# Graph convolution, gated mixture of experts, GraphSAGE and grouped expert layer

A Trainium2 kernel in raw Bass, and a series of changes to it. Each change is traced through the code, then its result is given.

The kernel streams weight slabs through four slots: SP loads `raw[slot]`, ACT rounds it into `w_hi[slot]`, and `w_lo[slot]` receives the remainder, from DVE for every slab but the first. PE multiplies each weight matrix as three products of high and low parts, accumulating in PSUM banks named `gate_ps`, `up_ps`, `misc` and `y`. For each expert pair PE computes gate and up, ACT applies Silu, DVE multiplies by up and, for every pair but pair 0, by the routing weight that `pair_spread` puts into `misc`, and `pair_out` adds the product of the result and the pair's output weights to `y`. ACT, DVE and PE each run an unrolled start, a `Fori` loop of four pairs a trip, and an unrolled tail. Counting semaphores order everything; a wait names the pair or slab number, so it is right only while the n-th increment belongs to the n-th item.

## The inputs

The reference program's inputs, by name, type and shape:

~~~text
x: float32 [256, 512]
src: int32 [8192]
dst: int32 [8192]
L0_gnn_weight: float32 [512, 512]
L0_gnn_bias: float32 [512]
L0_ffn_g_w: float32 [64, 512]
L0_ffn_gate_bias: float32 [64]
L0_ffn_w1: float32 [66, 512, 64]
L0_ffn_w2: float32 [66, 64, 512]
L0_ffn_w3: float32 [66, 512, 64]
L1_gnn_W_l: float32 [512, 512]
L1_gnn_W_r: float32 [512, 512]
L1_gnn_b: float32 [512]
L1_ffn_ln_scale: float32 [512]
L1_ffn_ln_bias: float32 [512]
L1_ffn_shared_in_w: float32 [2048, 512]
L1_ffn_shared_out_w: float32 [512, 1024]
L1_ffn_shared_out_b: float32 [512]
L1_ffn_expert_in_w: float32 [2048, 512]
L1_ffn_expert_out_weight: float32 [8, 512, 1024]
L1_ffn_expert_out_bias: float32 [8, 512]
L1_ffn_group_gate_w: float32 [2, 512]
L1_ffn_expert_gate_w: float32 [8, 512]
L1_ffn_group_bias: float32 [2]
L1_ffn_expert_bias: float32 [8]
~~~

## The kernel

This version passes the check below. Parts that the changes do not touch are left out, as marked.

~~~python
from contextlib import ExitStack
import concourse.bass as bass
from concourse import mybir
F32 = mybir.dt.float32
F32R = mybir.dt.float32r
BF16 = mybir.dt.bfloat16
I32 = mybir.dt.int32
U32 = mybir.dt.uint32
ALU = mybir.AluOpType
ACT = mybir.ActivationFunctionType
AX = mybir.AxisListType
P = 128
TOKENS, FEATURES, EDGES = 256, 512, 8192
TILES = TOKENS // P
CHUNKS = FEATURES // P
EDGE_COLS = EDGES // P
LN_EPS = 1e-5
EXPERTS, TOP_K, PAIRS, ROUTED_PAIRS = 64, 6, 33, 32
UNITS, HIDDEN_CHUNKS, EXPERTS1, GROUPS = 16, 8, 8, 2
GATES1 = EXPERTS1 + GROUPS
SLOTS = 4
SLAB_W = 2048
PAIR_W = 1536
UNIT_W = 1024
GCN_SLAB = 0
PAIR_SLAB = 1
SAGE_R_SLAB = PAIR_SLAB + PAIRS
SAGE_L_SLAB = SAGE_R_SLAB + 1
IN_SLAB = SAGE_L_SLAB + 1
IN_SLABS = UNITS // 2
OUT_SLAB = IN_SLAB + IN_SLABS
OUT_SLABS = 2 + 2 * EXPERTS1
SLABS = OUT_SLAB + OUT_SLABS
HOT_COLS, HOT_BUFS = 4, 4
HOT_GROUPS = EDGE_COLS // HOT_COLS
HOT_ROUNDS = HOT_GROUPS // HOT_BUFS
LOOP_FIRST, LOOP_ROUNDS = 3, 6
LOOP_END = LOOP_FIRST + LOOP_ROUNDS * SLOTS
BIG = 1e30
def slab_width(s):
    return PAIR_W if PAIR_SLAB <= s < SAGE_R_SLAB else SLAB_W
def used_value(s):
    return s + 1 if s < IN_SLAB else s + 1 - IN_SLABS
def build(nc, x_in, src_in, dst_in, gcn_w_in, gcn_b_in, pairs_in, gates_in, gate_bias_in,
          sage_r_in, sage_l_in, sage_b_in, ln_scale_in, ln_bias_in, units_in, outs_in, out_bias_in,
          gate1_bias_in, out):
    with ExitStack() as ctx:
        def sb(name, shape, dt=F32):
            return ctx.enter_context(nc.sbuf_tensor(name, shape, dt))
        def sem(name):
            return ctx.enter_context(nc.semaphore(name))
        raw = [sb(f"raw{i}", [P, SLAB_W]) for i in range(SLOTS)]
# ... lines 53 to 58 left out
        sage_b = sb("sage_b", [P, FEATURES])
        gate_bias = sb("gate_bias", [P, EXPERTS])
        gate1_bias = sb("gate1_bias", [P, GATES1])
        out_bias = sb("out_bias", [EXPERTS1 + 1, FEATURES])
# ... lines 63 to 128 left out
        bank = [ctx.enter_context(nc.psum_tensor(f"bank{i}", [P, 512], F32)) for i in range(8)]
# ... lines 130 to 165 left out
        def tile_of(a, t):
            return a[:, :, t * P:(t + 1) * P]
        def low_wait(eng, s):
            eng.wait_ge(lo_done, s)
        @block.sync
        def _(sp):
            def load(slot, source, width):
                sp.dma_start(raw[slot][:, 0:width], source).then_inc(raw_in[slot], 16)
            sp.dma_start(edges_i[:, 0, :], src_in.rearrange("(p j) -> p j", p=P)).then_inc(edges_in, 16)
            sp.dma_start(edges_i[:, 1, :], dst_in.rearrange("(p j) -> p j", p=P)).then_inc(edges_in, 16)
# ... lines 176 to 218 left out
        def _(pool):
            chain = [0]
            def link(ins):
                chain[0] += 1
                ins.then_inc(pool_chain, 1)
                pool.wait_ge(pool_chain, chain[0])
# ... lines 225 to 231 left out
            def inverse_roots(n):
                for t in range(TILES):
                    pool.wait_ge(var_ready, TILES * (n - 1) + t + 1)
                    nc.gpsimd.tensor_tensor(rstd[:, t:t + 1], var_eps[:, t:t + 1], minus_half[:, t:t + 1],
                                            ALU.pow).then_inc(rstd_ready, 1)
            inverse_roots(1)
            pool.wait_ge(hi_done, GCN_SLAB + 1)
            nc.gpsimd.tensor_tensor(w_lo[0][:], raw[0][:], w_hi[0][:].bitcast(F32), ALU.subtract).then_inc(gcn_lo_done, 1)
            nc.gpsimd.tensor_copy(iota_f[:], iota_i[:, 0:EXPERTS]).then_inc(pool_const, 1)
            link(nc.gpsimd.memset(diag[:], 0.0))
            nc.gpsimd.affine_select(out=diag[:], in_=diag[:], compare_op=ALU.not_equal, fill=1.0, base=0,
# ... lines 243 to 264 left out
        def _(act):
            act.dma_start(gcn_b[:], gcn_b_in.partition_broadcast(P)).then_inc(consts_in, 16)
            act.wait_ge(pad_done, 1)
            act.dma_start(gates[:, :, 0:EXPERTS + GATES1], gates_in).then_inc(consts_in, 16)
            act.dma_start(gate_bias[:], gate_bias_in.partition_broadcast(P)).then_inc(consts_in, 16)
            act.dma_start(sage_b[:], sage_b_in.partition_broadcast(P)).then_inc(consts_in, 16)
            act.dma_start(gate1_bias[:], gate1_bias_in.partition_broadcast(P)).then_inc(consts_in, 16)
            act.dma_start(out_bias[:], out_bias_in).then_inc(consts_in, 16)
            def high(s, slot, width, used=None):
                act.wait_ge(raw_in[slot], (s - slot) * (16 // SLOTS) + 16)
                if used is not None:
                    act.wait_ge(slab_used, used)
                nc.scalar.activation(w_hi[slot][:, 0:width], raw[slot][:, 0:width], ACT.Copy).then_inc(hi_done, 1)
            def split_transposed(n):
                for t in range(TILES):
                    act.wait_ge(transposed, TILES * n + t + 1)
                    nc.scalar.activation(tile_of(zT_hi, t), misc[t][:].rearrange("p (c n) -> p c n", c=CHUNKS),
                                         ACT.Copy).then_inc(zT_hi_done, 1)
            def copy_logits(n):
                act.wait_ge(logitsT_ready, n)
                nc.scalar.activation(logitsT[:], misc[1][:, 0:TOKENS], ACT.Copy).then_inc(logitsT_copied, 1)
            high(0, 0, SLAB_W)
            split_transposed(0)
            act.wait_ge(consts_in, 16 * 6)
            nc.scalar.activation(gates_hi[:], gates[:], ACT.Copy).then_inc(gates_hi_done, 1)
            high(PAIR_SLAB, PAIR_SLAB, PAIR_W)
            for t in range(TILES):
                act.wait_ge(hot_used, HOT_GROUPS)
                nc.scalar.activation(count_t[:, t, :], gate_ps[t][:, 0:TOKENS], ACT.Copy).then_inc(count_copied, 1)
            for t, ready in enumerate((u_ps_ready, slab_used)):
                act.wait_ge(ready, 1)
                act.wait_ge(dinv_ready, 1)
                nc.scalar.activation(u_hi[:, t, :], y[t][:], ACT.Copy, scale=dinv[:, t:t + 1]).then_inc(u_hi_done, 1)
            for s in range(PAIR_SLAB + 1, SLOTS):
                high(s, s, PAIR_W)
            split_transposed(1)
            copy_logits(1)
            def act_silu(k, q, source=None):
                act.wait_ge(up_ready, k + 1)
                nc.scalar.activation(silu[q][:], (source or gate_ps[q])[:, 0:TOKENS], ACT.Silu).then_inc(silu_done, 1)
            def act_g_high(k, q, dest=None):
                act.wait_ge(g_done, k + 1)
                nc.scalar.activation(g_hi[q][:] if dest is None else dest, g[q][:], ACT.Copy).then_inc(g_hi_done, 1)
            for t in range(TILES):
                act.wait_ge(max_ready, 1)
                nc.scalar.activation(probs[:, t, :], misc[0][:, t * P:t * P + EXPERTS], ACT.Exp,
                                     bias=neg_max[:, t:t + 1], accum_out=exp_sum[:, t:t + 1]).then_inc(exp_ready, 1)
            act_silu(0, 0)
            act.wait_ge(comb_ready, TILES)
            nc.scalar.activation(comb_parts[:, :, :, 0, :], comb_by_place, ACT.Copy).then_inc(comb_hi_done, 1)
            act_g_high(0, 0)
            act.wait_ge(combT_ps, 1)
            nc.scalar.activation(combT[:], misc[0][:, 0:TOKENS], ACT.Copy).then_inc(combT_ready, 1)
            act.wait_ge(combT_ready, 1)
            act.dma_start(comb_rows.bitcast(F32).rearrange("r (a n) -> r a n", n=TOKENS),
                          combT[:].bitcast(F32)).then_inc(rows_in, 16)
            act_silu(1, 1)
            high(4, 0, PAIR_W, used=1)
            act_g_high(1, 1)
            high(5, 1, PAIR_W, used=2)
            act_silu(2, 0)
            act_g_high(2, 0)
            high(6, 2, PAIR_W, used=3)
            with act.Fori(0, LOOP_ROUNDS) as i:
                for j in range(SLOTS):
                    p = SLOTS * i + (LOOP_FIRST + j)
                    act_silu(p, (LOOP_FIRST + j) % 2)
                    act_g_high(p, (LOOP_FIRST + j) % 2)
                    high(p + 4, (LOOP_FIRST + j) % SLOTS, PAIR_W, used=p + 1)
            for p in range(LOOP_END, PAIRS):
                act_silu(p, p % 2)
                act_g_high(p, p % 2)
                high(p + 4, (p + 4) % SLOTS, slab_width(p + 4), used=p + 1)
            high(IN_SLAB + 1, (IN_SLAB + 1) % SLOTS, SLAB_W, used=used_value(IN_SLAB - 3))
            split_transposed(2)
            for b in range(2):
# ... lines 341 to 343 left out
            for s in (IN_SLAB + 2, IN_SLAB + 3):
                high(s, s % SLOTS, SLAB_W, used=used_value(s - SLOTS))
            split_transposed(3)
            copy_logits(2)
            with act.Fori(0, IN_SLABS // SLOTS) as i:
                for j in range(SLOTS):
                    for v in range(2):
                        unit = (2 * SLOTS) * i + (2 * j + v)
                        act_silu(PAIRS + unit, (PAIRS + v) % 2, pair_banks[(2 * j + v) % 4][0])
                        act_g_high(PAIRS + unit, (PAIRS + v) % 2, hid_hi[:, bass.ds(unit * TOKENS, TOKENS)])
                    high(SLOTS * i + (IN_SLAB + SLOTS + j), (IN_SLAB + j) % SLOTS, SLAB_W)
            act.wait_ge(exp1_in, 1)
            nc.scalar.activation(p1[:], e1[:], ACT.Exp).then_inc(exp1_done, 1)
            high(12 * SLOTS, 0, SLAB_W, used=used_value(11 * SLOTS))
            act.wait_ge(count1T_ps, 1)
            nc.scalar.activation(count1T[:], misc[1][0:EXPERTS1 + 1, 0:TOKENS], ACT.Copy).then_inc(count1T_ready, 1)
            with act.Fori(0, 3) as i:
                for j in range(1, SLOTS + 1):
# ... lines 362 to 365 left out
        def _(dve):
            chain = [0]
            def link(ins):
                chain[0] += 1
                ins.then_inc(dve_chain, 1)
                dve.wait_ge(dve_chain, chain[0])
            def count(ins):
                chain[0] += 1
                ins.then_inc(dve_chain, 1)
                return chain[0]
            def done(value):
                dve.wait_ge(dve_chain, value)
            def norm_stats(source, t, factor=1.0, eps=LN_EPS):
                link(nc.vector.bn_stats(stats[:, t, :], source[:, t, :]))
                link(nc.vector.bn_aggr(mean_var[:, t, :], stats[:, t, :]))
                nc.vector.tensor_scalar(var_eps[:, t:t + 1], mean_var[:, t, 1:2], factor, eps, ALU.mult,
                                        ALU.add).then_inc(var_ready, 1)
            def norm_apply(source, t, n):
                dve.wait_ge(rstd_ready, TILES * (n - 1) + t + 1)
                nc.vector.tensor_scalar(z[:, t, :], source[:, t, :], mean_var[:, t, 0:1], rstd[:, t:t + 1],
                                        ALU.subtract, ALU.mult).then_inc(z_ready, 1)
            def add_and_norm(add, n):
                link(add(0))
                norm_stats(resid, 0)
                added_1 = count(add(1))
                norm_apply(resid, 0, n)
                done(added_1)
                norm_stats(resid, 1)
                norm_apply(resid, 1, n)
            def low(s, slot, width):
                dve.wait_ge(hi_done, s + 1)
                nc.vector.tensor_tensor(w_lo[slot][:, 0:width], raw[slot][:, 0:width],
                                        w_hi[slot][:, 0:width].bitcast(F32), ALU.subtract).then_inc(lo_done, 1)
            def low_transposed(n):
                for t in range(TILES):
                    dve.wait_ge(zT_hi_done, TILES * (n if n < 3 else n + 1) + t + 1)
                    nc.vector.tensor_tensor(tile_of(zT_lo, t), misc[t][:].rearrange("p (c n) -> p c n", c=CHUNKS),
                                            tile_of(zT_hi, t).bitcast(F32), ALU.subtract).then_inc(zT_lo_done, 1)
            dve.wait_ge(edges_in, 32)
            link(nc.vector.tensor_copy(edges_b[:], edges_i[:]))
            def hot_group(group, b):
                nc.vector.tensor_tensor(
                    hot[b],
                    edges_b[:, :, bass.ds(group * HOT_COLS, HOT_COLS)].unsqueeze(2).to_broadcast([P, 2, TOKENS, HOT_COLS]),
                    iota_b[:].unsqueeze(1).to_broadcast([P, 2, TOKENS, HOT_COLS]), ALU.is_equal).then_inc(hot_ready, 1)
            dve.wait_ge(pool_const, 1)
            for b in range(HOT_BUFS):
                hot_group(b, b)
            dve.wait_ge(x_in_s, 16)
            for t in range(TILES):
                norm_stats(x, t)
            for b in range(HOT_BUFS):
                dve.wait_ge(hot_used, b + 1)
                hot_group(HOT_BUFS + b, b)
                if b == 0:
                    for t in range(TILES):
                        norm_apply(x, t, 1)
            low_transposed(0)
            with dve.Fori(0, HOT_ROUNDS - 2) as i:
                for b in range(HOT_BUFS):
# ... lines 426 to 428 left out
            for t in range(TILES):
                dve.wait_ge(count_copied, t + 1)
                dve.wait_ge(count_flipped, t + 1)
                link(nc.vector.tensor_tensor(both_ways[:, t, :], up_ps[t][:, 0:TOKENS], count_t[:, t, :], ALU.add))
                nc.vector.scalar_tensor_tensor(adj[:, t, :], both_ways[:, t, :], 1.0, diag[:, t, :], ALU.min, ALU.add,
                                               accum_out=deg[:, t:t + 1]).then_inc(deg_ready, 1)
            for t in range(TILES):
                link(nc.vector.tensor_reduce(in_deg[:, t:t + 1], up_ps[t][:, 0:TOKENS], axis=AX.X, op=ALU.add))
            link(nc.vector.tensor_scalar(in_deg[:], in_deg[:], 1.0, None, ALU.max))
            link(nc.vector.reciprocal(rdeg[:], in_deg[:]))
            dve.wait_ge(dinv_ready, 1)
            for t in range(TILES):
                dve.wait_ge(u_hi_done, t + 1)
                nc.vector.scalar_tensor_tensor(u_lo[:, t, :], y[t][:], dinv[:, t:t + 1], u_hi[:, t, :].bitcast(F32),
                                               ALU.mult, ALU.subtract).then_inc(u_lo_done, 1)
            low(PAIR_SLAB, PAIR_SLAB, PAIR_W)
            dve.wait_ge(bias_added, TILES)
            def add_gcn(t):
                dve.wait_ge(gcn_ready, t + 1)
                return nc.vector.scalar_tensor_tensor(resid[:, t, :], gate_ps[t][:], dinv[:, t:t + 1], resid[:, t, :],
                                                      ALU.mult, ALU.add)
            add_and_norm(add_gcn, 2)
            low_transposed(1)
            for s in range(PAIR_SLAB + 1, SLOTS):
                low(s, s, PAIR_W)
            dve.wait_ge(logits_ready, 1)
            scores = misc[0][:, 0:TILES * P].rearrange("p (t e) -> p t e", e=P)[:, :, 0:EXPERTS]
            link(nc.vector.tensor_reduce(neg_max[:], scores, axis=AX.X, op=ALU.max))
            nc.vector.tensor_scalar(neg_max[:], neg_max[:], -1.0, None, ALU.mult).then_inc(max_ready, 1)
            dve.wait_ge(exp_ready, TILES)
            link(nc.vector.reciprocal(exp_rec[:], exp_sum[:]))
            step = [count(nc.vector.scalar_tensor_tensor(picked[:, t, :], probs[:, t, :], exp_rec[:, t:t + 1],
                                                         gate_bias[:], ALU.mult, ALU.add)) for t in range(TILES)]
            after = []
            for t in range(TILES):
                done(step[t])
                after.append(count(nc.vector.max(top[:, t, :], picked[:, t, :])))
            step = after
            after = []
            for t in range(TILES):
                done(step[t])
                after.append(count(nc.vector.max_index(top_i[:, t, :], top[:, t, :], picked[:, t, :])))
# ... lines 471 to 492 left out
                    replaced[:, t, :], iota_f[:], top_f[:, t, TOP_K + 1:TOP_K + 2], not_top[:, t, :],
                    ALU.is_equal, ALU.add)))
            step = after
            link(nc.vector.tensor_scalar(exp_rec[:], exp_rec[:], -1.0, None, ALU.mult))
            for t in range(TILES):
                done(step[t])
                nc.vector.scalar_tensor_tensor(comb[:, t, :], probs[:, t, :], exp_rec[:, t:t + 1], replaced[:, t, :],
                                               ALU.mult, ALU.mult).then_inc(comb_ready, 1)
            dve.wait_ge(silu_done, 1)
            nc.vector.tensor_tensor(g[0][:], silu[0][:], up_ps[0][:, 0:TOKENS], ALU.mult).then_inc(g_done, 1)
            dve.wait_ge(comb_hi_done, 1)
            nc.vector.tensor_tensor(comb_parts[:, :, :, 1, :], comb_by_place, comb_parts[:, :, :, 0, :].bitcast(F32),
                                    ALU.subtract).then_inc(comb_lo_done, 1)
            dve.wait_ge(g_hi_done, 1)
            nc.vector.tensor_tensor(g_lo[0][:], g[0][:], g_hi[0][:].bitcast(F32), ALU.subtract).then_inc(g_lo_done, 1)
            def multiply(p, q):
                dve.wait_ge(silu_done, p + 1)
                nc.vector.tensor_tensor(glu[q][:], silu[q][:], up_ps[q][:, 0:TOKENS], ALU.mult).then_inc(glu_done, 1)
            def split_g(k, hi, lo, q):
                dve.wait_ge(g_hi_done, k + 1)
                nc.vector.tensor_tensor(lo, g[q][:], hi.bitcast(F32), ALU.subtract).then_inc(g_lo_done, 1)
            def weigh(p, q):
                dve.wait_ge(spread, p)
                dve.wait_ge(glu_done, p)
                nc.vector.tensor_tensor(g[q][:], glu[q][:], misc[q][:, 0:TOKENS], ALU.mult).then_inc(g_done, 1)
                split_g(p, g_hi[q][:], g_lo[q][:], q)
            multiply(1, 1)
            low(4, 0, PAIR_W)
            weigh(1, 1)
            multiply(2, 0)
            weigh(2, 0)
            low(5, 1, PAIR_W)
            with dve.Fori(0, LOOP_ROUNDS) as i:
                for j in range(SLOTS):
                    p = SLOTS * i + (LOOP_FIRST + j)
                    multiply(p, (LOOP_FIRST + j) % 2)
                    weigh(p, (LOOP_FIRST + j) % 2)
                    low(p + 3, (LOOP_FIRST + j + 3) % SLOTS, PAIR_W)
            for p in range(LOOP_END, PAIRS):
                multiply(p, p % 2)
                weigh(p, p % 2)
                if p + 3 < SAGE_L_SLAB:
                    low(p + 3, (p + 3) % SLOTS, slab_width(p + 3))
            dve.wait_ge(slab_used, SAGE_R_SLAB)
            add_and_norm(lambda t: nc.vector.tensor_tensor(resid[:, t, :], resid[:, t, :], y[t][:], ALU.add), 3)
            low_transposed(2)
            low(SAGE_L_SLAB, SAGE_L_SLAB % SLOTS, SLAB_W)
            for b in range(2):
                dve.wait_ge(zT_hi_done, 6 + b + 1)
                nc.vector.tensor_tensor(aggT_lo[:, 2 * b:2 * b + 2, :],
                                        gate_ps[b][:].rearrange("p (c n) -> p c n", c=2),
                                        aggT_hi[:, 2 * b:2 * b + 2, :].bitcast(F32), ALU.subtract).then_inc(zT_lo_done, 1)
            low(IN_SLAB, IN_SLAB % SLOTS, SLAB_W)
            dve.wait_ge(bias_added, 2 * TILES)
            for t, (ready, value) in enumerate(((sage_ready, 1), (slab_used, SAGE_R_SLAB + 1))):
                dve.wait_ge(ready, value)
                link(nc.vector.tensor_tensor(x[:, t, :], x[:, t, :], up_ps[t][:], ALU.add))
            dve.wait_ge(affine_in, 32)
            for t, (ready, value) in enumerate(((sage_ready, 2), (slab_used, SAGE_L_SLAB + 1))):
                dve.wait_ge(ready, value)
                link(nc.vector.scalar_tensor_tensor(resid[:, t, :], y[t][:], rdeg[:, t:t + 1], x[:, t, :],
                                                    ALU.mult, ALU.add))
                norm_stats(resid, t, 1.0 + LN_EPS, LN_EPS * LN_EPS)
                nc.vector.scalar_tensor_tensor(z[:, t, :], resid[:, t, :], mean_var[:, t, 0:1], ln_scale,
                                               ALU.subtract, ALU.mult).then_inc(scaled, 1)
                dve.wait_ge(rstd_ready, 3 * TILES + t + 1)
                dve.wait_ge(scaled, t + 1)
                nc.vector.scalar_tensor_tensor(z[:, t, :], z[:, t, :], rstd[:, t:t + 1], ln_bias,
                                               ALU.mult, ALU.add).then_inc(z_ready, 1)
            low_transposed(3)
            for s in (IN_SLAB + 1, IN_SLAB + 2):
                low(s, s % SLOTS, SLAB_W)
            dve.wait_ge(logits_ready, 2)
            nc.vector.tensor_tensor(
                logits1[:], misc[1][:, 0:TILES * P].rearrange("p (t e) -> p t e", e=P)[:, :, EXPERTS:EXPERTS + GATES1],
                gate1_bias[:].unsqueeze(1).to_broadcast([P, TILES, GATES1]), ALU.add).then_inc(logits1_ready, 1)
            with dve.Fori(0, IN_SLABS // SLOTS) as i:
                for j in range(SLOTS):
                    for v in range(2):
                        unit = (2 * SLOTS) * i + (2 * j + v)
                        q = (PAIRS + v) % 2
                        dve.wait_ge(silu_done, unit + (PAIRS + 1))
                        nc.vector.tensor_tensor(g[q][:], silu[q][:], pair_banks[(2 * j + v) % 4][1][:, 0:TOKENS],
                                                ALU.mult).then_inc(g_done, 1)
                        split_g(PAIRS + unit, hid_hi[:, bass.ds(unit * TOKENS, TOKENS)],
                                hid_lo[:, bass.ds(unit * TOKENS, TOKENS)], q)
                    low(SLOTS * i + (IN_SLAB + SLOTS - 1 + j), (IN_SLAB - 1 + j) % SLOTS, SLAB_W)
            dve.wait_ge(logits1_ready, 1)
            nc.vector.tensor_tensor(group_on[:, :, 0], logits1[:, :, EXPERTS1], logits1[:, :, EXPERTS1 + 1],
                                    ALU.is_ge).then_inc(dve_chain, 1)
            chain[0] += 1
            link(nc.vector.tensor_tensor(group_on[:, :, 1], logits1[:, :, EXPERTS1 + 1], logits1[:, :, EXPERTS1],
                                         ALU.is_gt))
            link(nc.vector.tensor_scalar(group_pen[:], group_on[:], BIG, -BIG, ALU.mult, ALU.add))
            def spread_group(a, t):
                return a[:, t, :].unsqueeze(2).to_broadcast([P, GROUPS, EXPERTS1 // GROUPS])
            def by_group(a, t):
                return a[:, t, 0:EXPERTS1].rearrange("p (g e) -> p g e", g=GROUPS)
            for t in range(TILES):
                link(nc.vector.tensor_tensor(by_group(e1, t), by_group(logits1, t), spread_group(group_on, t), ALU.mult))
                link(nc.vector.tensor_tensor(by_group(e1, t), by_group(e1, t), spread_group(group_pen, t), ALU.add))
            link(nc.vector.tensor_reduce(neg_max[:], e1[:], axis=AX.X, op=ALU.max))
# ... lines 595 to 598 left out
            link(nc.vector.reciprocal(exp_rec[:], exp_sum[:]))
            link(nc.vector.tensor_tensor(p1[:], p1[:], exp_rec[:].unsqueeze(2).to_broadcast([P, TILES, EXPERTS1]), ALU.mult))
            link(nc.vector.tensor_scalar(group_pen[:], group_on[:], -1.0, None, ALU.add))
            for t in range(TILES):
                link(nc.vector.tensor_tensor(by_group(e1, t), by_group(p1, t), spread_group(group_pen, t), ALU.add))
# ... lines 604 to 621 left out
            for t in range(TILES):
                dve.wait_ge(shared_ready, t + 1)
                nc.vector.tensor_tensor(resid[:, t, :], resid[:, t, :], pair_banks[0][t][:], ALU.add).then_inc(added, 1)
            def add_expert(e, q, signal):
                for t in range(TILES):
                    if t == 0:
                        dve.wait_ge(expert_ready, e + 1)
                    else:
                        dve.wait_ge(slab_used, 2 * e + used_value(OUT_SLAB + 3))
                    dve.wait_ge(added, TILES * e + (t + 1))
                    nc.vector.scalar_tensor_tensor(resid[:, t, :], pair_banks[1 - q][t][:],
                                                   comb1[:, t, bass.ds(e, 1)], resid[:, t, :],
                                                   ALU.mult, ALU.add).then_inc(signal, 1)
            with dve.Fori(0, 3) as i:
                for q in range(2):
# ... lines 637 to 643 left out
        def _(pe):
            def product(dest, left, right, start, stop):
                (lh, ll), (rh, rl) = left, right
                nc.tensor.matmul(dest, lh, rh, start=start, stop=False)
                nc.tensor.matmul(dest, lh, rl, start=False, stop=False)
                return nc.tensor.matmul(dest, ll, rh, start=False, stop=stop)
            def parts(a, index):
                return a[0][index], a[1][index]
            def transpose_tokens(n):
                for t in range(TILES):
                    pe.wait_ge(z_ready, TILES * n + t + 1)
                    for c in range(CHUNKS):
                        last = nc.tensor.transpose(misc[t][:, c * P:(c + 1) * P], z[:, t, c * P:(c + 1) * P], ident[:])
                    last.then_inc(transposed, 1)
            activ, agg = (zT_hi, zT_lo), (aggT_hi, aggT_lo)
            def dense(dest, left, s, ready):
                slot = s % SLOTS
                pe.wait_ge(hi_done, s + 1)
                low_wait(pe, s)
                for t, signal in enumerate((ready, slab_used)):
                    dense_tile(dest[t], left, slot, t, signal)
            def dense_tile(dest, left, slot, t, signal):
                for c in range(CHUNKS):
                    last = product(dest[:], parts(left, (slice(None), c, slice(t * P, (t + 1) * P))),
                                   (w_hi[slot][:, c * FEATURES:(c + 1) * FEATURES],
                                    w_lo[slot][:, c * FEATURES:(c + 1) * FEATURES]), c == 0, c == CHUNKS - 1)
                last.then_inc(signal, 1)
            def gate_and_up(slot, offset, banks):
                for k, dest in enumerate(banks):
                    for c in range(CHUNKS):
                        at = offset + (k * CHUNKS + c) * P
                        last = product(dest[:, 0:TOKENS], (w_hi[slot][:, at:at + P], w_lo[slot][:, at:at + P]),
                                       parts(activ, (slice(None), c, slice(None))), c == 0, c == CHUNKS - 1)
                last.then_inc(up_ready, 1)
                return last
            def count_group(group, b, start=False, stop=False):
                pe.wait_ge(hot_ready, group + 1)
                for j in range(HOT_COLS):
                    for t in range(TILES):
                        last = nc.tensor.matmul(gate_ps[t][:, 0:TOKENS], hot[b][:, 0, t * P:(t + 1) * P, j],
                                                hot[b][:, 1, :, j], start=start and j == 0,
                                                stop=stop and j == HOT_COLS - 1)
                last.then_inc(hot_used, 1)
            def count_round(r):
                for b in range(HOT_BUFS):
                    count_group(HOT_BUFS * r + b, b, start=r == 0 and b == 0,
                                stop=r == HOT_ROUNDS - 1 and b == HOT_BUFS - 1)
# ... lines 691 to 720 left out
            def router(n):
                pe.wait_ge(zT_hi_done, TILES * n)
                pe.wait_ge(zT_lo_done, TILES * n)
                for c in range(CHUNKS):
                    last = product(misc[1][:, 0:TOKENS], parts((gates_hi, gates_lo), (slice(None), c, slice(None))),
                                   parts(activ, (slice(None), c, slice(None))), c == 0, c == CHUNKS - 1)
                last.then_inc(logitsT_ready, 1)
            def router_flip(n, dest):
                pe.wait_ge(logitsT_copied, n)
                for t in range(TILES):
                    last = nc.tensor.transpose(dest[:, t * P:(t + 1) * P], logitsT[:, t * P:(t + 1) * P], ident[:])
                last.then_inc(logits_ready, 1)
            router(2)
            def pair_in(p, slot, q):
                s = p + PAIR_SLAB
                pe.wait_ge(hi_done, s + 1)
                low_wait(pe, s)
                return gate_and_up(slot, 0, (gate_ps[q], up_ps[q]))
            def pair_spread(p, q):
                nc.tensor.matmul(misc[q][:, 0:TOKENS], pair_sel[:], comb_rows[:, bass.ds((p - 1) * TOKENS, TOKENS)],
                                 start=True, stop=True).then_inc(spread, 1)
            def pair_out(p, slot, q, start=False, stop=False):
                pe.wait_ge(g_lo_done, p + 1)
                for t in range(TILES):
                    last = product(y[t][:], (g_hi[q][:, t * P:(t + 1) * P], g_lo[q][:, t * P:(t + 1) * P]),
                                   (w_hi[slot][:, 2 * FEATURES:PAIR_W], w_lo[slot][:, 2 * FEATURES:PAIR_W]), start, stop)
                last.then_inc(slab_used, 1)
                return last
            router_flip(1, misc[0])
            pair_in(0, 1, 0)
            pair_in(1, 2, 1)
            pe.wait_ge(comb_hi_done, 1)
            pe.wait_ge(comb_lo_done, 1)
            for t in range(TILES):
                last = nc.tensor.transpose(misc[0][:, t * P:(t + 1) * P],
                                           comb_parts[:, t].rearrange("p k part a -> p (k part a)").bitcast(F32), ident[:])
            last.then_inc(combT_ps, 1)
            pair_out(0, 1, 0, start=True)
            pair_in(2, 3, 0)
            pe.wait_ge(rows_in, 16)
            pe.wait_ge(pair_sel_done, 1)
            pair_spread(1, 1)
            pair_spread(2, 0)
            pe.wait_ge(glu_done, 1)
            pair_in(3, 0, 1)
            pair_out(1, 2, 1)
            pair_spread(3, 1)
            pair_out(2, 3, 0)
            with pe.Fori(0, LOOP_ROUNDS) as i:
                for j in range(SLOTS):
                    p = SLOTS * i + (LOOP_FIRST + j)
                    slot = (LOOP_FIRST + j + PAIR_SLAB) % SLOTS
                    q = (LOOP_FIRST + j) % 2
                    pair_in(p + 1, (slot + 1) % SLOTS, 1 - q)
                    pair_spread(p + 1, 1 - q)
                    pair_out(p, slot, q)
            for p in range(LOOP_END, PAIRS):
                if p + 1 < PAIRS:
                    pair_in(p + 1, (p + 2) % SLOTS, (p + 1) % 2)
                    pair_spread(p + 1, (p + 1) % 2)
                pair_out(p, (p + 1) % SLOTS, p % 2, stop=p == PAIRS - 1)
            transpose_tokens(2)
            for b in range(2):
# ... lines 784 to 789 left out
            pe.wait_ge(zT_lo_done, 6)
            dense(up_ps, activ, SAGE_R_SLAB, sage_ready)
            pe.wait_ge(zT_lo_done, 8)
            dense(y, agg, SAGE_L_SLAB, sage_ready)
# ... lines 794 to 796 left out
            with pe.Fori(0, IN_SLABS // SLOTS) as i:
                for j in range(SLOTS):
# ... lines 799 to 801 left out
                    for v in range(2):
# ... lines 803 to 806 left out
                        gate_and_up((IN_SLAB + j) % SLOTS, v * UNIT_W, pair_banks[(2 * j + v) % 4])
            def hidden(unit, t):
                at = unit * TOKENS + t * P
                return hid_hi[:, at:at + P], hid_lo[:, at:at + P]
            def out_half(first_unit, dest, s, slot, half, stop=True, ready=None):
                pe.wait_ge(hi_done, s + half + 1)
                low_wait(pe, s + half)
                for t in range(TILES):
                    for c in range(CHUNKS):
                        last = product(dest[t][:], hidden(first_unit + half * CHUNKS + c, t),
                                       (w_hi[slot + half][:, c * FEATURES:(c + 1) * FEATURES],
                                        w_lo[slot + half][:, c * FEATURES:(c + 1) * FEATURES]),
                                       half == 0 and c == 0, stop and half == 1 and c == CHUNKS - 1)
                    if t == 0 and ready is not None:
                        last.then_inc(ready, 1)
                last.then_inc(slab_used, 1)
            def expert_half(s, slot, q, half):
                out_half(HIDDEN_CHUNKS, pair_banks[1 - q], s, slot, half, ready=expert_ready if half == 1 else None)
            def add_biases(dest):
                pe.wait_ge(count1_ready, 1)
                for n in range(TILES):
                    last = nc.tensor.transpose(misc[1][:, n * P:(n + 1) * P], count1[:, n, :], ident[:])
                last.then_inc(count1T_ps, 1)
                pe.wait_ge(count1T_ready, 1)
                for t in range(TILES):
                    nc.tensor.matmul(dest[t][:], count1T[:, t * P:(t + 1) * P], out_bias[:], start=False,
                                     stop=True).then_inc(shared_ready, 1)
            pe.wait_ge(g_lo_done, PAIRS + UNITS - 3)
            for half in range(2):
                out_half(0, pair_banks[0], OUT_SLAB, 0, half, stop=False)
            pe.wait_ge(g_lo_done, PAIRS + UNITS)
            first = OUT_SLAB + 2
            expert_half(first, first % SLOTS, 0, 0)
# ... lines 840 to 850 left out
_OUT = ((TOKENS, FEATURES), "float32")
def _slabs(**a):
    import numpy as np
    def chunks(w):
        k, n = w.shape
        return w.reshape(k // P, P, n).transpose(1, 0, 2).reshape(P, -1)
    def pair_in(w):
        return w.reshape(PAIRS, 2, CHUNKS, P, 64).transpose(0, 3, 2, 1, 4).reshape(PAIRS, P, -1)
    def units(w):
        return w.reshape(2, HIDDEN_CHUNKS, P, CHUNKS, P).transpose(1, 4, 0, 3, 2).reshape(HIDDEN_CHUNKS, P, -1)
    def outs(w):
        e = w.shape[0]
        return w.transpose(0, 2, 1).reshape(e, 2, CHUNKS, P, FEATURES).transpose(0, 1, 3, 2, 4).reshape(2 * e, P, -1)
# ... lines 864 to 879 left out
def kernel(**inputs):
# ... lines 881 to 885 left out
    for name, a in _slabs(**{k: np.asarray(v) for k, v in inputs.items()}).items():
        a = np.ascontiguousarray(a)
        arrays[f"in_{name}"] = a
        args.append(nc.dram_tensor(f"in_{name}", a.shape, mybir.dt.from_np(a.dtype), kind="ExternalInput").ap())
    args.append(nc.dram_tensor("out", _OUT[0], mybir.dt.from_np(np.dtype(_OUT[1])), kind="ExternalOutput").ap())
# ... lines 891 to 893 left out
~~~

## The check

Each version is built for the chip and then run in the instruction-level simulator with its race detector on. The run must end, and the outputs must be finite and agree with the reference within bounds. A version can fail by a data race (a PSUM bank conflict among them), a semaphore race, a deadlock, NaN or inf, wrong values, a read of memory that it has not written, or a refusal by the build. The simulator fills memory that was never written with NaN and refuses most reads of bytes that still belong to an earlier tile.

## Change 1, to the kernel above

~~~diff
--- before.py
+++ after.py
@@ -34,7 +34,7 @@
 HOT_COLS, HOT_BUFS = 4, 4
 HOT_GROUPS = EDGE_COLS // HOT_COLS
 HOT_ROUNDS = HOT_GROUPS // HOT_BUFS
-LOOP_FIRST, LOOP_ROUNDS = 3, 6
+LOOP_FIRST, LOOP_ROUNDS = 3, 7
 LOOP_END = LOOP_FIRST + LOOP_ROUNDS * SLOTS
 BIG = 1e30
 def slab_width(s):
~~~

The change raises LOOP_ROUNDS from 6 to 7, so that LOOP_END becomes 31 and the Fori loops take over pairs that the unrolled tails handled. Two things are to be checked: whether every slab that high and low split inside the loops is no wider than PAIR_W, and whether the slots and semaphore counts of the shortened tails continue those of the loops.

On ACT the loop calls `high(p + 4, (LOOP_FIRST + j) % SLOTS, PAIR_W, used=p + 1)` for p from 3 to 30, which covers slabs 7 to 34. SAGE_R_SLAB is 1 + 33 = 34, and `slab_width(34)` is 2048. In the seventh trip with j = 3, p is 30 and the slot is 6 % 4 = 2, so slab 34 fills only columns 0 to 1535 of `w_hi[2]`. The earlier slabs of slot 2, from 2 through 30, were also split at PAIR_W, so columns 1536 to 2047 were never written. DVE's own loop ends at slab 33, a pair slab.

After the loops ACT goes on with slab 35 in slot 3, and PE with pair 32 in slot 1, so slots and counts continue. DVE's tail at p = 31 calls `low(p + 3, (p + 3) % SLOTS, slab_width(p + 3))`: slot 2, width 2048. Its wait for `hi_done` 35 is met by the narrow split. The subtraction then reads `w_hi[2][:, 0:width]`, including 512 unwritten columns, before `dense(up_ps, activ, SAGE_R_SLAB, sage_ready)` may start.

Verdict: it reads memory that it has not written, or goes out of bounds.

Result: the version read memory that it had not written, or went out of bounds.

~~~text
RuntimeError: Attempt to read data for sbuf tensor w_hi2 (id: 12) accessed memory that's partially uninitialized
~~~

## Change 2, to the kernel above

~~~diff
--- before.py
+++ after.py
@@ -34,7 +34,7 @@
 HOT_COLS, HOT_BUFS = 4, 4
 HOT_GROUPS = EDGE_COLS // HOT_COLS
 HOT_ROUNDS = HOT_GROUPS // HOT_BUFS
-LOOP_FIRST, LOOP_ROUNDS = 3, 6
+LOOP_FIRST, LOOP_ROUNDS = 2, 7
 LOOP_END = LOOP_FIRST + LOOP_ROUNDS * SLOTS
 BIG = 1e30
 def slab_width(s):
~~~

The change sets LOOP_FIRST to 2 and LOOP_ROUNDS to 7, so the pair loops run from 2 to 29, and leaves the lines before each loop as printed. Two things are to be checked: whether pair_out adds each pair to y exactly once, and whether hi_done and lo_done still count the slabs in the order that pair_in assumes.

Before its loop PE runs `pair_out(0, 1, 0, start=True)`, `pair_out(1, 2, 1)` and `pair_out(2, 3, 0)`. The loop's first p is now 2, and its `pair_out(p, slot, q)` multiplies slab 3 into `y` again. The loop ends at 29 and the tail covers 30 to 32, so pair 2 counts twice.

ACT's loop opens with slab 6, already split by `high(6, 2, PAIR_W, used=3)`, so `hi_done` reaches 8 with slabs 0 to 6 done. DVE repeats slab 5, so `lo_done` reaches 6 with slabs 1 to 5 done. Both counts run one ahead.

The doubled sum shows only in the final comparison, and `lo_done` 6 comes at the end of DVE's first loop step, which breaks before that. There `weigh` with p = 2 waits for `glu_done` 2, which the `multiply(2, 0)` before the loop raised. The loop's own `multiply` writes `glu[0]` and raises 3, and this `weigh` does not wait for that. `weigh` reads `glu[0]` straight after it. The Trainium skill's VectorE page says that the engine's drain does not make such a same-engine read safe.

Verdict: it fails with a data race.

Result: the version failed with a data race.

~~~text
RaceCondition: Single-core race (core 0)
READ(glu0) without proper synchronization with prior op WRITE(glu0) which is DVE instruction #85, but this READ is only synchronized with DVE instructions through #82.
Prior Instruction I-839 : DVE TensorTensor wait:S[silu_done]>=R[DVE_tmp_836] out=[dt.float32@glu0_set:[[256, 128], [1, 256]]] in=[dt.float32@silu0_set:[[256, 128], [1, 256]], dt.float32@bank4_set:[[512, 128], [1, 256]]] op=AluOpType.mult  update:S[glu_done]++1
Current Instruction I-844 : DVE TensorTensor wait:S[glu_done]>=R[DVE_tmp_840] out=[dt.float32@g0_set:[[256, 128], [1, 256]]] in=[dt.float32@glu0_set:[[256, 128], [1, 256]], dt.float32@bank6_set:[[512, 128], [1, 256]]] op=AluOpType.mult  update:S[g_done]++1
~~~

## Change 3, to the kernel above

~~~diff
--- before.py
+++ after.py
@@ -34,7 +34,7 @@
 HOT_COLS, HOT_BUFS = 4, 4
 HOT_GROUPS = EDGE_COLS // HOT_COLS
 HOT_ROUNDS = HOT_GROUPS // HOT_BUFS
-LOOP_FIRST, LOOP_ROUNDS = 3, 6
+LOOP_FIRST, LOOP_ROUNDS = 3, 7
 LOOP_END = LOOP_FIRST + LOOP_ROUNDS * SLOTS
 BIG = 1e30
 def slab_width(s):
@@ -318,8 +318,8 @@
             act.wait_ge(combT_ready, 1)
             act.dma_start(comb_rows.bitcast(F32).rearrange("r (a n) -> r a n", n=TOKENS),
                           combT[:].bitcast(F32)).then_inc(rows_in, 16)
+            high(4, 0, PAIR_W, used=1)
             act_silu(1, 1)
-            high(4, 0, PAIR_W, used=1)
             act_g_high(1, 1)
             high(5, 1, PAIR_W, used=2)
             act_silu(2, 0)
@@ -505,32 +505,28 @@
                                     ALU.subtract).then_inc(comb_lo_done, 1)
             dve.wait_ge(g_hi_done, 1)
             nc.vector.tensor_tensor(g_lo[0][:], g[0][:], g_hi[0][:].bitcast(F32), ALU.subtract).then_inc(g_lo_done, 1)
-            def multiply(p, q):
-                dve.wait_ge(silu_done, p + 1)
-                nc.vector.tensor_tensor(glu[q][:], silu[q][:], up_ps[q][:, 0:TOKENS], ALU.mult).then_inc(glu_done, 1)
-            def split_g(k, hi, lo, q):
+            def gated(k, q, weighted, dest=None, source=None):
+                dve.wait_ge(silu_done, k + 1)
+                if weighted:
+                    nc.vector.tensor_tensor(glu[q][:], silu[q][:], up_ps[q][:, 0:TOKENS], ALU.mult).then_inc(glu_done, 1)
+                    dve.wait_ge(spread, k)
+                    dve.wait_ge(glu_done, k)
+                    nc.vector.tensor_tensor(g[q][:], glu[q][:], misc[q][:, 0:TOKENS], ALU.mult).then_inc(g_done, 1)
+                else:
+                    nc.vector.tensor_tensor(g[q][:], silu[q][:], source[:, 0:TOKENS], ALU.mult).then_inc(g_done, 1)
                 dve.wait_ge(g_hi_done, k + 1)
+                hi, lo = (g_hi[q][:], g_lo[q][:]) if dest is None else dest
                 nc.vector.tensor_tensor(lo, g[q][:], hi.bitcast(F32), ALU.subtract).then_inc(g_lo_done, 1)
-            def weigh(p, q):
-                dve.wait_ge(spread, p)
-                dve.wait_ge(glu_done, p)
-                nc.vector.tensor_tensor(g[q][:], glu[q][:], misc[q][:, 0:TOKENS], ALU.mult).then_inc(g_done, 1)
-                split_g(p, g_hi[q][:], g_lo[q][:], q)
-            multiply(1, 1)
-            low(4, 0, PAIR_W)
-            weigh(1, 1)
-            multiply(2, 0)
-            weigh(2, 0)
-            low(5, 1, PAIR_W)
+            for p in range(1, LOOP_FIRST):
+                gated(p, p % 2, True)
+                low(p + 3, (p + 3) % SLOTS, PAIR_W)
             with dve.Fori(0, LOOP_ROUNDS) as i:
                 for j in range(SLOTS):
                     p = SLOTS * i + (LOOP_FIRST + j)
-                    multiply(p, (LOOP_FIRST + j) % 2)
-                    weigh(p, (LOOP_FIRST + j) % 2)
+                    gated(p, (LOOP_FIRST + j) % 2, True)
                     low(p + 3, (LOOP_FIRST + j + 3) % SLOTS, PAIR_W)
             for p in range(LOOP_END, PAIRS):
-                multiply(p, p % 2)
-                weigh(p, p % 2)
+                gated(p, p % 2, True)
                 if p + 3 < SAGE_L_SLAB:
                     low(p + 3, (p + 3) % SLOTS, slab_width(p + 3))
             dve.wait_ge(slab_used, SAGE_R_SLAB)
@@ -570,12 +566,8 @@
                 for j in range(SLOTS):
                     for v in range(2):
                         unit = (2 * SLOTS) * i + (2 * j + v)
-                        q = (PAIRS + v) % 2
-                        dve.wait_ge(silu_done, unit + (PAIRS + 1))
-                        nc.vector.tensor_tensor(g[q][:], silu[q][:], pair_banks[(2 * j + v) % 4][1][:, 0:TOKENS],
-                                                ALU.mult).then_inc(g_done, 1)
-                        split_g(PAIRS + unit, hid_hi[:, bass.ds(unit * TOKENS, TOKENS)],
-                                hid_lo[:, bass.ds(unit * TOKENS, TOKENS)], q)
+                        gated(PAIRS + unit, (PAIRS + v) % 2, False, source=pair_banks[(2 * j + v) % 4][1],
+                              dest=(hid_hi[:, bass.ds(unit * TOKENS, TOKENS)], hid_lo[:, bass.ds(unit * TOKENS, TOKENS)]))
                     low(SLOTS * i + (IN_SLAB + SLOTS - 1 + j), (IN_SLAB - 1 + j) % SLOTS, SLAB_W)
             dve.wait_ge(logits1_ready, 1)
             nc.vector.tensor_tensor(group_on[:, :, 0], logits1[:, :, EXPERTS1], logits1[:, :, EXPERTS1 + 1],
@@ -757,12 +749,12 @@
             last.then_inc(combT_ps, 1)
             pair_out(0, 1, 0, start=True)
             pair_in(2, 3, 0)
+            pe.wait_ge(glu_done, 1)
+            pair_in(3, 0, 1)
             pe.wait_ge(rows_in, 16)
             pe.wait_ge(pair_sel_done, 1)
             pair_spread(1, 1)
             pair_spread(2, 0)
-            pe.wait_ge(glu_done, 1)
-            pair_in(3, 0, 1)
             pair_out(1, 2, 1)
             pair_spread(3, 1)
             pair_out(2, 3, 0)
~~~

The change sets LOOP_ROUNDS to 7, merges multiply, weigh and split_g into gated, and moves high(4, 0, PAIR_W, used=1) and pair_in(3, 0, 1) earlier. Two things are to be checked: whether high fills every column of w_hi that dense reads for SAGE_R_SLAB, and whether low(4) can raise lo_done for pair_in(3, 0, 1) without needing a spread that PE raises afterwards.

With LOOP_END at 31, ACT's loop reaches p = 30 and splits slab 34, which is SAGE_R_SLAB, at PAIR_W into `w_hi[2]`. `dense` reads four chunks of 512 there, and slot 2 held only pair slabs before, so columns 1536 to 2047 are never filled. The first reader would be DVE's tail at p = 31, far behind the start-up lines.

In the start-up, `lo_done` stands at 3 after slabs 1, 2 and 3. DVE then runs `gated(p, p % 2, True)` with p = 1, and `low(p + 3, (p + 3) % SLOTS, PAIR_W)` for slab 4 follows it. `gated` raises `glu_done` to 1 and then stops at `dve.wait_ge(spread, k)` with k = 1.

PE passes `pe.wait_ge(glu_done, 1)`, and ACT's early `high(4, 0, PAIR_W, used=1)` supplies `hi_done` 5. `pair_in(3, 0, 1)` then waits for `lo_done` 4. The fourth increment is slab 4's, behind DVE's wait for `spread` 1. That spread is `pair_spread(1, 1)`, which PE issues after `pair_in(3, 0, 1)`. Each engine waits for the other, and the narrow slab is never reached.

Verdict: it deadlocks.

Result: the version deadlocked.

~~~text
DeadlockException: Deadlock detected!
simulate(): machine quiescent with 47 timeline(s) still parked — deadlock:
  core 0 I-1638: parked on DeviceAcquire { device: Engine { engine: PE, component: WAIT_STAGE }, role: OTHER, parts: DeviceParts { mask: 65535, mode: 0 } }
  core 0 I-1638: parked on SemWait { wait: SyncWait { sync_type: semaphore, id: 109, ant_name: Some("lo_done"), wait_mode: sem_ge_imm, wait_value: Some(4), wait_reg: None }, receive_overhead_ns: 29 }
  core 0 I-1639: parked on DeviceAcquire { device: Engine { engine: PE, component: WAIT_STAGE }, role: OTHER, parts: DeviceParts { mask: 65535, mode: 0 } }
  core 0 I-1640: parked on DeviceAcquire { device: Engine { engine: PE, component: WAIT_STAGE }, role: OTHER, parts: DeviceParts { mask: 65535, mode: 0 } }
[cut]
~~~
